# A change to a kernel

A Trainium2 kernel in raw Bass. Each change is traced through the code before it is run; then its result is given, and at the end why.

## The inputs

From the reference program:

~~~python
kernel_name = 'mk_macaron_d2_jaxref_r8_e0b0c8'
~~~

The reference program's inputs, by name, type and shape:

~~~text
L0_attn_x: float32 [4, 512, 128]
L0_attn_wq: float32 [128, 128]
L0_attn_wk: float32 [128, 128]
L0_attn_wv: float32 [128, 128]
L0_attn_out_w: float32 [128, 128]
L0_attn_out_b: float32 [128]
L0_ffn_q_node_w: float32 [15, 128]
L0_ffn_q_node_b: float32 [15]
L0_ffn_q_w1: float32 [16, 128, 64]
L0_ffn_q_b1: float32 [16, 64]
L0_ffn_q_w2: float32 [16, 64, 128]
L0_ffn_q_b2: float32 [16, 128]
L0_ffn_k_node_w: float32 [15, 128]
L0_ffn_k_node_b: float32 [15]
L0_ffn_k_w1: float32 [16, 128, 64]
L0_ffn_k_b1: float32 [16, 64]
L0_ffn_k_w2: float32 [16, 64, 128]
L0_ffn_k_b2: float32 [16, 128]
L0_ffn_v_node_w: float32 [15, 128]
L0_ffn_v_node_b: float32 [15]
L0_ffn_v_w1: float32 [16, 128, 64]
L0_ffn_v_b1: float32 [16, 64]
L0_ffn_v_w2: float32 [16, 64, 128]
L0_ffn_v_b2: float32 [16, 128]
L1_attn_norm_w: float32 [128]
L1_attn_W_in: float32 [128, 512]
L1_attn_conv_w: float32 [256, 4]
L1_attn_conv_b: float32 [256]
L1_attn_W_x: float32 [256, 96]
L1_attn_W_dt: float32 [64, 256]
L1_attn_b_dt: float32 [256]
L1_attn_A_log: float32 [256, 16]
L1_attn_D: float32 [256]
L1_attn_W_out: float32 [256, 128]
L1_ffn_gate_w: float32 [8, 128]
L1_ffn_gate_bias: float32 [8]
L1_ffn_w1: float32 [8, 256, 128]
L1_ffn_w2: float32 [8, 128, 256]
L1_ffn_w3: float32 [8, 256, 128]
L1_ffn_sw1: float32 [256, 128]
L1_ffn_sw2: float32 [128, 256]
L1_ffn_sw3: float32 [256, 128]
~~~

## The kernel

This version passes the check below. Parts that the changes do not touch are left out, as marked.

~~~python
from contextlib import ExitStack
import numpy as np
import concourse.bass as bass
from concourse import mybir
F32 = mybir.dt.float32
F32R = mybir.dt.float32r
BF16 = mybir.dt.bfloat16
ALU = mybir.AluOpType
ACT = mybir.ActivationFunctionType
AX_X = mybir.AxisListType.X
P = 128
T = 512
NT = T // P
BATCHES = 4
PAIRS = BATCHES // 2
LEAVES, LEAF_W, TREES = 16, 64, 3
M1 = LEAVES * LEAF_W // P
STEPS = TREES * M1
EXPERTS, MLPS = 8, 9
MSTEPS = MLPS * 2
HEADS, DH, SLOTS = 16, 8, 6
NSTATE, NHALF = 16, 2
EPS = 1e-5
LEAF_SCALE = float(np.float32(1.0) / np.sqrt(P).astype(np.float32))
HEAD_SCALE = float(1.0 / np.sqrt(np.float32(DH)))
LAYERS = ["ffn", "mha", "ffn", "moe", "mamba", "moe"]
UNITS = [(kind, batch) for kind in LAYERS for batch in range(2)]
COUNT = {kind: sum(1 for u in UNITS if u[0] == kind) for kind in LAYERS}
COUNT["unit"], COUNT["pair"] = len(UNITS), 1
PART_RUNS = [(0, 3, 0), (3, 2, 1), (5, 1, 2)]
QUADS = HEADS // 4
SLOTS_4 = [(0, 0, 4)] + [(qt, h, n) for qt, n in ((1, 2), (2, 1), (3, 1)) for h in range(0, 4, n)]
NS1 = len(SLOTS_4)
STEPS_4 = 2 * NT
NS2 = QUADS * STEPS_4
def heads_plan():
    early, rate = NS1 + 11, 1.5
    jobs = [("slot", n) for n in range(QUADS * NS1)]
    for quad in range(QUADS):
        jobs.insert((quad + 1) * NS1 + quad + 2, ("turn", quad))
    plan = {-1: jobs[:early]}
    for step in range(NS2):
        at = [int(early + rate * (step + n)) for n in range(2)]
        plan[step] = jobs[at[0]:at[1]]
        if step % STEPS_4 == 5 and step > STEPS_4:
            plan[step].append(("rows", step // STEPS_4 - 1))
    plan[NS2] = [("rows", QUADS - 1)]
    return plan
HEADS_PLAN = heads_plan()
HEADS_JOBS = [job for step in sorted(HEADS_PLAN) for job in HEADS_PLAN[step]]
DVE_STAGES = {0: "stats", 2: "rows", 4: "rms", 6: "low", 8: "first", 10: "second", 12: "third",
              14: "fourth", 15: "ranks", 16: "combine", 17: "row"}
POOL_STAGES = {0: "guess", 3: "rms", 8: "exp 0", 9: "exp 1", 10: "exp 2", 11: "exp 3"}
ACT_STAGES = {5: "high", 8: "exp 0"}
PE_STAGES = {4: "turn", 7: "first", 9: "second", 11: "third", 13: "fourth", 18: "weights"}
HEAD_DVE_STAGES = {0: "stats", 2: "rows", 6: "low", 7: "first", 9: "second", 10: "third", 11: "fourth", 12: "k first",
                   14: "k second", 15: "k rest", 16: "k last"}
HEAD_ACT_STAGES = {5: "high", 10: "q 0", 11: "q 1", 12: "q 2", 15: "k 0", 16: "k 1", 17: "k 2"}
HEAD_PE_STAGES = {4: "turn", 7: "first", 9: "second", 12: "k first", 14: "k second"}
FFN_LAG = 7
MOE_LAG = 2
ATTEND_AT = {0: [("values", 0)], 1: [("score", 2), ("turn", 1)], 3: [("turn", 2), ("score", 3)],
             5: [("weigh", 0), ("weigh", 1), ("weigh", 2), ("turn", 3)], 7: [("weigh", 3)]}
EXPS = [f"exp {t}" for t in range(NT)]
HEAD_PARTS = [f"{side} {c}" for side in "qk" for c in range(3)]
HEAD_ROTATIONS = ["first", "second", "k first", "k second"]
HEAD_RESIDUALS = ["third", "fourth", "k rest", "k last"]
HEAD_LAG = 11
def stage_at(table, i, kind):
    late = ("turn", "high", "low")
    if kind == "mha" and table is not POOL_STAGES:
        for own, ahead in ((DVE_STAGES, HEAD_DVE_STAGES), (ACT_STAGES, HEAD_ACT_STAGES), (PE_STAGES, HEAD_PE_STAGES)):
            if table is own:
                return ahead.get(i)
    if kind == "mamba":
        table = {n + 2 * (name in late): name for n, name in table.items() if name in late + ("stats", "rows", "rms", "guess")}
    return table.get(i)
MAX_ROW = SLOTS * DH
class Signal:
    def __init__(self, sem, kind, per, step=1):
        self.sem, self.kind, self.per, self.step = sem, kind, per, step
        self.made = 0
    def by(self, instruction):
        self.made += 1
        instruction.then_inc(self.sem, self.step)
    def at(self, k, i):
        assert 0 <= k * self.per + i and i < self.per and k < COUNT[self.kind]
        return (k * self.per + i + 1) * self.step
    def whole(self):
        assert self.made == self.per * COUNT[self.kind], (self.made, self.per, self.kind)
def program(nc, A, out):
    with ExitStack() as ctx:
        def sb(name, shape, dt=F32, stack=ctx):
            return stack.enter_context(nc.sbuf_tensor(name, shape, dt))
        def sem(name):
            return ctx.enter_context(nc.semaphore(name))
        bank = ctx.enter_context(nc.psum_tensor("bank", [P, 8, T], F32))
        fw1 = [sb(f"fw1_{s}", [P, TREES, M1 * P], F32R) for s in "hl"]
        fw2 = [sb(f"fw2_{s}", [P, TREES, M1, P], F32R) for s in "hl"]
        mw = [sb(f"mw_{s}", [P, MLPS, 6, P], F32R) for s in "hl"]
        aw = [sb(f"aw_{s}", [P, 5, P], F32R) for s in "hl"]
        win = [sb(f"win_{s}", [P, 4, P], F32R) for s in "hl"]
        rw = [sb(f"rw_{s}", [P, 96 + EXPERTS], F32R) for s in "hl"]
        biasw = sb("biasw", [P, TREES * (M1 * P + P)], BF16)
        b1w = biasw[:, 0:TREES * M1 * P].rearrange("p (t n) -> p t n", t=TREES)
        b2w = biasw[:, TREES * M1 * P:].rearrange("p (t n) -> p t n", t=TREES)
        owT = sb("owT", [P, P])
        out_b = sb("out_b", [P, P])
        half = sb("half", [P, NT, EXPERTS])
        euler = sb("euler", [P, NT, EXPERTS])
        wx = sb("wx", [P, NHALF, 96])
        wdt = sb("wdt", [64, NHALF, P])
        wout = sb("wout", [P, NHALF, P])
        taps = sb("taps", [P, 4, P])
        col = sb("col", [P, 20])
        leaf_thr, node_b, norm_w = (col[:, i:i + 1] for i in range(3))
        conv_w = col[:, 5:13].rearrange("p (m c) -> p m c", m=NHALF)
        conv_b, b_dt, d_skip = col[:, 13:15], col[:, 15:17], col[:, 17:19]
        amat = sb("amat", [P, NHALF, NSTATE])
        gate_b = sb("gate_b", [P, EXPERTS])
        tri = sb("tri", [P, EXPERTS, EXPERTS])
        ident = sb("ident", [P, P])
        cbf = sb("cbf", [P, 3, P], BF16)
        identb, mask_qk, mask_kq = cbf[:, 0, :], cbf[:, 1, :], cbf[:, 2, :]
        tree = sb("tree", [96, TREES, P], BF16)
        pick = sb("pick", [96, 32], BF16)
        X = sb("X", [P, 2, NT, P])
        xn = sb("xn", [P, 2, NT, P])
        xT = [sb(f"xT_{s}", [P, 2, T], F32R) for s in "hl"]
        R = sb("R", [P, 2, TREES, T], BF16)
        xm = [R[:, p, 0:2, :].rearrange("p a t -> p (a t)").bitcast(F32).rearrange("p (t d) -> p t d", t=NT)
              for p in range(2)]
        cmp = [R[:, p, 1:3, :].rearrange("p a t -> p (a t)").bitcast(F32)
               .rearrange("p (c t a b) -> p c t a b", c=2, t=NT, a=EXPERTS) for p in range(2)]
        dbit = sb("dbit", [96, T], BF16)
        st = sb("st", [P, NT, 6])
        mv = sb("mv", [P, NT, 2])
        small = sb("small", [P, 8, NT])
        lnv, y0, ve, y2, rstd, gmax, gsum, grec = (small[:, i, :] for i in range(8))
        gbuf = sb("gbuf", [P, 8, NT, EXPERTS])
        glog, gexp, gsc, gbi, grank, gcmb, gr1, gr2 = (gbuf[:, i] for i in range(8))
        cparts = sb("cparts", [P, NT, 96], BF16)
        s = ExitStack()
        stage_fw1 = sb("stage_fw1", [P, TREES, M1 * P], F32, s)
        stage_fw2 = sb("stage_fw2", [P, TREES, M1, P], F32, s)
        stage_b = sb("stage_b", [P, TREES * (M1 * P + P)], F32, s)
        rest_b = sb("rest_b", [P, TREES * (M1 * P + P)], F32, s)
        stage_m8 = sb("stage_m8", [P, 6 * P], F32, s)
        s.close()
        stage_ma, stage_mb = stage_fw1[:].rearrange("p t n -> p (t n)"), stage_fw2[:].rearrange("p t m d -> p (t m d)")
        spare = R[:].rearrange("p a b t -> p (a b t)").bitcast(F32)
        stage_aw, stage_win, stage_rw = spare[:, 0:640], spare[:, 640:1152], spare[:, 1152:1152 + 96 + EXPERTS]
        mwf = [mw[c][:].rearrange("p e n d -> p (e n d)") for c in range(2)]
        HALF_MW = EXPERTS * 3 * P
        splits = [("fw1_in", [fw1[c][:].rearrange("p t n -> p (t n)") for c in range(2)],
                   stage_fw1[:].rearrange("p t n -> p (t n)")),
                  ("fw2_in", [fw2[c][:].rearrange("p t m d -> p (t m d)") for c in range(2)],
                   stage_fw2[:].rearrange("p t m d -> p (t m d)")),
                  ("small_in", [aw[c][:].rearrange("p n d -> p (n d)") for c in range(2)], stage_aw),
                  ("small_in", [win[c][:].rearrange("p n d -> p (n d)") for c in range(2)], stage_win),
                  ("small_in", [rw[c][:] for c in range(2)], stage_rw),
                  ("small_in", [mwf[c][:, 2 * HALF_MW:] for c in range(2)], stage_m8[:]),
                  ("mwa_in", [mwf[c][:, 0:HALF_MW] for c in range(2)], stage_ma),
                  ("mwb_in", [mwf[c][:, HALF_MW:2 * HALF_MW] for c in range(2)], stage_mb)]
        s = ExitStack()
        f_h = [sb(f"f_h{c}", [P, 4, T], F32R, s) for c in "hl"]
        f_q = [sb(f"f_q{c}", [P, T], F32R, s) for c in "hl"]
        f_k = [sb(f"f_k{c}", [P, T], F32R, s) for c in "hl"]
        f_vT = sb("f_vT", [P, T], F32, s)
        f_v = sb("f_v", [P, NT, P], F32, s)
        f_p = sb("f_p", [P, 2, T], F32, s)
        f_pT = sb("f_pT", [P, NT, T], F32, s)
        f_s = sb("f_s", [P, 5, NT], F32, s)
        s.close()
        s = ExitStack()
        m_sl = sb("m_sl", [P, 2, T], F32, s)
        m_t = sb("m_t", [P, 2, T], F32, s)
# ... lines 178 to 196 left out
        def a_rot(p):
            return [xn[:, b].rearrange("p t d -> p (t d)") for b in (p, 1 - p)]
# ... lines 199 to 216 left out
        stack_dram = nc.dram_tensor("stack_dram", [2, 2, P // 2, HEADS // 2, T], BF16, kind="Internal").ap()
        max_dram = nc.dram_tensor("max_dram", [QUADS, 12, T], BF16, kind="Internal").ap()
        signals = []
        def sig(name, kind, per, step=1):
            signals.append(Signal(sem(name), kind, per, step))
            return signals[-1]
# ... lines 223 to 294 left out
        a_rld = sig("a_rld", "pair", 1, 16)
        a_s1 = sig("a_s1", "mha", QUADS * NS1)
        a_m1 = sig("a_m1", "mha", QUADS * NS1)
        a_mpt = sig("a_mpt", "mha", QUADS)
        a_mtr = sig("a_mtr", "mha", QUADS)
        a_mok = sig("a_mok", "mha", QUADS)
# ... lines 301 to 319 left out
        n_bc1 = sig("n_bc1", "mamba", 1)
        n_bcp = sig("n_bcp", "mamba", 1)
        n_mids = sig("n_mids", "mamba", 1)
        n_bcm = sig("n_bcm", "mamba", 1)
        n_dtp = sig("n_dtp", "mamba", 2)
        n_abss = sig("n_abss", "mamba", 2)
        n_us = sig("n_us", "mamba", 1)
        n_lns = sig("n_lns", "mamba", 1)
        n_a1 = sig("n_a1", "mamba", 1)
        n_lows = sig("n_lows", "mamba", 1)
        n_poss = sig("n_poss", "mamba", 2)
        n_dts = sig("n_dts", "mamba", 1)
        n_dtxs = sig("n_dtxs", "mamba", 1)
        n_br = sig("n_br", "mamba", NSTATE)
        n_cr = sig("n_cr", "mamba", NSTATE)
        n_das = sig("n_das", "mamba", 2 * NSTATE)
        n_csc = sig("n_csc", "mamba", NSTATE)
        n_dbs = sig("n_dbs", "mamba", 2 * NSTATE)
        n_scan = sig("n_scan", "mamba", 2 * NSTATE)
        n_hcs = sig("n_hcs", "mamba", 2 * NSTATE)
        n_ya = sig("n_ya", "mamba", 2 * NSTATE)
        n_y = sig("n_y", "mamba", 2)
        n_o = sig("n_o", "mamba", 1)
        kth = [sum(1 for v in UNITS[:u] if v[0] == UNITS[u][0]) for u in range(len(UNITS))]
        NU = len(UNITS)
        def runs_on(u):
            return UNITS[u] in (("ffn", 0), ("moe", 0))
        def done_before(u):
            return 4 * sum(not runs_on(v) for v in range(u))
        def unit_end(eng, j, u):
            if runs_on(u):
                return
            eng.drain().then_inc(unit_done, 1)
            if u < NU - 1:
                eng.wait_ge(unit_done, done_before(u + 1))
            else:
                eng.wait_ge(pair_done, j + 1)
        def job_bank(i):
            return (4, 5, 2, 3)[i % 4] if i < len(HEADS_PLAN[-1]) - 8 else 4 + i % 2
        def flat(ap):
            return ap.rearrange("p a b -> p (a b)")
        numbers = [x.num for x in (unit_done, x_in, x_out, x_next, dve_step)] + [x.sem.num for x in signals]
        assert numbers == list(range(unit_done.num, unit_done.num + len(numbers)))
        block = ctx.enter_context(nc.Block())
        NSMALL = 17
        @block.sync
        def _(sp):
            def load(dst, name, signal, part=slice(None)):
                sp.dma_start(dst, A[name][:, part] if name == "mw" else A[name]).then_inc(arrived[signal], 16)
            load(splits[0][2], "fw1", "fw1_in")
            load(stage_b[:], "bias", "bias_in")
            load(splits[1][2], "fw2", "fw2_in")
            small = [(stage_aw, "aw"), (stage_win, "win"), (stage_rw, "rw")] + \
                    [(t[:], name) for t, name in ((owT, "owT"), (wx, "wx"), (wdt, "wdt"), (wout, "wout"), (col, "col"),
                                                  (amat, "a_log"), (gate_b, "gate_b"), (tri, "tri"), (ident, "ident"),
                                                  (out_b, "out_b"), (cbf, "cbf"), (tree, "tree"), (pick, "pick"))]
            assert len(small) + 1 == NSMALL
            for dst, name in small:
                load(dst, name, "small_in")
            load(stage_m8[:], "mw", "small_in", slice(2 * HALF_MW, None))
            sp.dma_start(X[:, 0], A["x"][0].rearrange("t p d -> p t d")).then_inc(x_first, 16)
            sp.wait_ge(low_done, 1)
            load(stage_ma, "mw", "mwa_in", slice(0, HALF_MW))
            sp.wait_ge(low_done, 2)
            load(stage_mb, "mw", "mwb_in", slice(HALF_MW, 2 * HALF_MW))
            for side, name in enumerate(("q_rows", "k_rows")):
                for odd in range(2):
                    sp.dma_start(stack_dram[side, odd, MAX_ROW:], A[name][:, odd]).then_inc(rows_in, 16)
            sp.wait_ge(rows_in, 64)
            with sp.Fori(0, PAIRS) as j:
                sp.dma_start(X[:, 1], A["x"][bass.ds(j * 2 + 1, 1)].rearrange("o t p d -> p (o t) d")).then_inc(x_in, 16)
                for u, (kind, p) in enumerate(UNITS):
                    k = kth[u]
                    if kind == "mha":
                        if k % 2 == 0:
                            sp.wait_ge(unit_done, done_before(u))
                        else:
                            sp.wait_ge(a_s2.sem, a_s2.at(k - 1, NS2 - 1))
                        sp.wait_ge(a_wr.sem, a_wr.at(k, 11))
# ... lines 399 to 412 left out
                    if u + 1 < NU and UNITS[u + 1][0] == "mha":
# ... lines 414 to 417 left out
                        for side in range(2):
                            sp.wait_ge(a_prt.sem, a_prt.at(k, 3 * side + 2))
                            for slot, n, part in PART_RUNS:
                                for odd in range(2):
                                    src = a_parts[64 * odd:64 * odd + 64]
                                    src = src[:, part:part + 1].to_broadcast([64, n, T]) if side == 0 else src[:, 0:n]
                                    dst = stack_dram[side, odd, DH * slot:DH * (slot + n)]
                                    a_wr.by(sp.dma_start(dst.rearrange("(c d) h t -> (d h) c t", c=n), src))
# ... lines 426 to 439 left out
        def _(pool):
            pool.memset(half[:], -0.5)
            pool.memset(euler[:], float(np.exp(np.float32(1.0))))
            pool.memset(cparts[:], 0.0)
# ... lines 444 to 450 left out
            def prologue(u, stage):
# ... lines 452 to 454 left out
                k = kth[u]
                if stage == "guess":
                    pool.wait_ge(g_var.sem, g_var.at(u, 0))
                    g_rsq.by(nc.gpsimd.tensor_tensor(y0, ve, half[:, :, 0], ALU.pow))
                if stage == "rms" and kind == "mamba":
                    pool.wait_ge(r_var.sem, r_var.at(k, 0))
                    r_rsq.by(nc.gpsimd.tensor_tensor(y0, ve, half[:, :, 0], ALU.pow))
                if stage in EXPS and kind == "moe" and UNITS[u - 1][0] == "moe":
                    t = EXPS.index(stage)
                    pool.wait_ge(e_sub.sem, e_sub.at(k, 0))
                    e_exp.by(nc.gpsimd.tensor_tensor(gexp[:, t], euler[:, t], glog[:, t], ALU.pow))
            def hand_over(u, i):
                if u + 1 < NU:
                    prologue(u + 1, stage_at(POOL_STAGES, i, UNITS[u + 1][0]))
            with pool.Fori(0, PAIRS) as j:
                prologue(0, "guess")
                for u, (kind, p) in enumerate(UNITS):
                    k = kth[u]
                    if kind == "ffn":
                        prologue(u + 1, "guess")
                    if kind == "moe":
                        for i in range(MSTEPS):
# ... lines 477 to 480 left out
                    if kind == "mha":
                        if k % 2 == 0:
                            for odd in (1, 0):
                                other = a_k[64 * (1 - odd):64 * (1 - odd) + 64, odd::2]
                                a_fill.by(nc.gpsimd.memset(other.bitcast(F32), 0.0))
                                pool.wait_ge(a_fill.sem, a_fill.at(0, 1 - odd))
                        prologue(u + 1, "guess")
                        if k % 2 == 0:
                            a_fill.by(nc.gpsimd.memset(a_v[:, :, :, DH:32], 1.0))
# ... lines 490 to 510 left out
        def _(act):
            def arrival(signal):
                act.wait_ge(arrived[signal], 16 * (NSMALL if signal == "small_in" else 1))
            def bias_part(first, src):
                bias_rows = biasw[first:P]
                nc.scalar.activation(bias_rows, src[first:P], ACT.Copy).then_inc(bias_act, 1)
            for n, (signal, dst, src) in enumerate(splits):
# ... lines 518 to 525 left out
                if n == 5:
                    act.wait_ge(bias_dve, 2)
                    bias_part(96, rest_b)
                    nc.scalar.activation(amat[:], amat[:], ACT.Exp).then_inc(amat_done, 1)
                    act.wait_ge(amat_done, 1)
                    nc.scalar.mul(amat[:], amat[:], -1.0).then_inc(amat_done, 1)
            act.wait_ge(split_done, len(splits))
            act.wait_ge(amat_done, 2)
            act.wait_ge(bias_act, 3)
            act.drain().then_inc(setup_done, 1)
            act.wait_ge(setup_done, 3)
            def prologue(j, u, stage):
# ... lines 538 to 541 left out
                if stage == "high":
                    act.wait_ge(g_tr.sem, g_tr.at(u, 0))
                    g_xh.by(act.activation(xT[0][:, p, :], bank[:, 7, :], ACT.Copy,
                                           scale=norm_w if kind == "mamba" else 1.0))
                if stage == "exp 0" and kind == "moe" and UNITS[u - 1][0] != "moe":
                    act.wait_ge(e_sub.sem, e_sub.at(k, 0))
                    for t in range(NT):
                        e_exp.by(act.activation(gexp[:, t], glog[:, t], ACT.Exp))
                if stage in HEAD_PARTS and kind == "mha":
                    side, c = divmod(HEAD_PARTS.index(stage), 3)
                    if c == 0:
                        act.wait_ge(a_rotd.sem, a_rotd.at(k, side))
                    else:
                        act.wait_ge(a_res.sem, a_res.at(k, 2 * side + c - 1))
                    if side == 1 and c == 0:
# ... lines 557 to 590 left out
            def probs(j, k, qt):
                act.wait_ge(f_max.sem, f_max.at(k, qt))
                if qt >= 2:
                    act.wait_ge(f_ptr.sem, f_ptr.at(k, qt - 2))
                f_prob.by(act.activation(f_p[:, qt % 2, :], bank[:, 5, :], ACT.Exp, bias=f_s[:, 1, qt:qt + 1],
                                         scale=LEAF_SCALE, accum_out=f_s[:, 2, qt:qt + 1]))
            def copy_pT(j, k, qt):
                act.wait_ge(f_ptr.sem, f_ptr.at(k, qt))
                f_pok.by(act.activation(f_pT[:, :, qt * P:(qt + 1) * P],
                                        bank[:, 6, :].rearrange("p (t q) -> p t q", t=NT), ACT.Copy))
# ... lines 601 to 618 left out
            def mha(j, u, k):
                hand_over(j, u, 5)
                max_rows(k, 0)
                for s_ in range(NS2):
# ... lines 623 to 626 left out
                        act.wait_ge(a_pv.sem, a_pv.at(k, (s_ - 4) // 2))
                    b = 2 * (s_ % 2)
                    a_e2.by(act.activation(a_p[:, s_ % 4, :, 0:w], bank[:, b:b + 2, 0:w], ACT.Exp))
                    if s_ % 8 == 3 and g >= 1:
                        heads_out(k, g - 1)
                    for job, n in HEADS_PLAN[s_]:
                        if job == "turn":
                            max_rows(k, n)
                    if s_ > HEAD_LAG + 5:
                        hand_over(j, u, s_ - HEAD_LAG)
                heads_out(k, 3)
                act.wait_ge(a_ctr.sem, a_ctr.at(k, 0))
                a_cok.by(act.activation(a_o[:], bank[:, 0, :], ACT.Copy))
            def max_rows(k, quad):
                act.wait_ge(a_mtr.sem, a_mtr.at(k, quad))
                if quad >= 1:
                    act.wait_ge(a_mwr.sem, a_mwr.at(k, quad - 1))
                b = job_bank(HEADS_JOBS.index(("turn", quad)))
                a_mok.by(act.activation(a_mT, bank[0:12, b, 0:T // 2].bitcast(BF16), ACT.Copy))
            def heads_out(k, g):
                act.wait_ge(a_pv.sem, a_pv.at(k, NT * g + NT - 1))
                if g >= 1:
                    act.wait_ge(a_otr.sem, a_otr.at(k, g - 1))
                a_osb.by(act.activation(a_o[:], bank[:, 6, :], ACT.Copy))
            def mamba(j, u, k):
                for m in range(2):
                    act.wait_ge(n_in.sem, n_in.at(k, m))
                    n_xps.by(act.activation(n_xp[:, m, 3:3 + T], bank[:, m, :], ACT.Copy))
                for m in range(2):
                    act.wait_ge(n_in.sem, n_in.at(k, 2 + m))
                    n_sil.by(act.activation(n_sz[:, m, :], bank[:, 2 + m, :], ACT.Silu))
                for m in range(2):
                    if m == 0:
                        act.wait_ge(n_cvs.sem, n_cvs.at(k, 0))
                        n_sil.by(act.activation(n_xc[:, m, :], n_cv[:, m, :], ACT.Silu))
                    else:
                        act.wait_ge(n_cvp.sem, n_cvp.at(k, 0))
                        n_sil.by(act.activation(n_xc[:, m, :], bank[:, 5, :], ACT.Silu, bias=conv_b[:, 1:2]))
                act.activation(lnv, half[:, 0, 0:NT], ACT.Exp)
                act.wait_ge(n_xdb.sem, n_xdb.at(k, 0))
                n_dtc.by(act.activation(n_dtr[:], bank[0:64, 4, :], ACT.Copy))
                n_bc1.by(act.activation(n_bc[64:96], bank[64:96, 4, :], ACT.Copy))
                for m in range(2):
                    act.wait_ge(n_dtp.sem, n_dtp.at(k, m))
                    n_abss.by(act.activation(n_abs[:, m, :], bank[:, m, :], ACT.Abs, bias=b_dt[:, m:m + 1]))
                act.wait_ge(n_abss.sem, n_abss.at(k, 1))
                n_us.by(act.activation(n_u[:], n_abs[:], ACT.Exp, scale=-1.0))
                act.wait_ge(n_us.sem, n_us.at(k, 0))
                n_lns.by(act.activation(n_ln[:], n_u[:], ACT.Ln, bias=1.0))
                for m in range(2):
                    n_poss.by(act.activation(n_pos[:, m, :], bank[:, m, :], ACT.Relu, bias=b_dt[:, m:m + 1]))
                act.wait_ge(n_dts.sem, n_dts.at(k, 0))
                for n in range(NSTATE):
                    for m in range(NHALF):
                        if n >= 1:
                            act.wait_ge(n_scan.sem, n_scan.at(k, 2 * n + m - 2))
                        n_das.by(act.activation(n_da[:, m, :], n_dt[:, m, :], ACT.Exp, scale=amat[:, m, n:n + 1]))
                    act.wait_ge(n_cr.sem, n_cr.at(k, n))
                    if n >= 2:
                        act.wait_ge(n_hcs.sem, n_hcs.at(k, 2 * n - 3))
                    n_csc.by(act.activation(n_cs[:, n % 2, :], bank[:, n % 2, :], ACT.Copy))
                    hand_over(j, u, n)
            def hand_over(j, u, i):
                if u + 1 < NU:
                    prologue(j, u + 1, stage_at(ACT_STAGES, i, UNITS[u + 1][0]))
            with act.Fori(0, PAIRS) as j:
                for stage in ACT_STAGES.values():
                    prologue(j, 0, stage)
                for u, (kind, p) in enumerate(UNITS):
                    {"ffn": ffn, "moe": moe, "mha": mha, "mamba": mamba}[kind](j, u, kth[u])
                    unit_end(act, j, u)
        @block.vector
        def _(dve):
            V = nc.vector
            for n, (_, dst, src) in enumerate(splits):
                dve.wait_ge(split_done, n + 1)
                V.tensor_tensor(dst[1], src, dst[0].bitcast(F32), ALU.subtract).then_inc(low_done, 1)
# ... lines 704 to 707 left out
                if n == 1:
                    dve.wait_ge(bias_act, 2)
                    V.tensor_tensor(rest_b[96:128, :], rest_b[96:128, :], biasw[96:128, :], ALU.subtract) \
                        .then_inc(bias_dve, 1)
            dve.wait_ge(low_done, len(splits))
            dve.wait_ge(bias_dve, 2)
            V.memset(ve, 1.0).then_inc(setup_done, 1)
            dve.wait_ge(setup_done, 3)
            steps = [0]
            def step(j, ins):
                steps[0] += 1
                ins.then_inc(dve_step, 1)
                dve.wait_ge(dve_step, steps[0])
            def newton(j):
                step(j, V.tensor_tensor(y2, y0, y0, ALU.mult))
                step(j, V.tensor_tensor(y2, y2, ve, ALU.mult))
                step(j, V.tensor_scalar(y2, y2, -0.5, 1.5, ALU.mult, ALU.add))
                step(j, V.tensor_tensor(rstd, y2, y0, ALU.mult))
            def stats(j, src):
                for t in range(NT):
                    ins = V.bn_stats(st[:, t, :], src[:, t, :])
                step(j, ins)
                for t in range(NT):
                    ins = V.bn_aggr(mv[:, t, :], st[:, t, :])
                step(j, ins)
            def prologue(j, u, stage):
# ... lines 734 to 736 left out
                k = kth[u]
                if stage == "stats":
                    if u < 2:
                        dve.wait_ge(*((x_first, 16), (x_in, 16))[u])
                    stats(j, X[:, p])
                    g_var.by(V.tensor_scalar(ve, mv[:, :, 1], EPS, None, ALU.add))
                if stage == "rows":
                    dve.wait_ge(g_var.sem, g_var.at(u, 0))
                    dve.wait_ge(g_rsq.sem, g_rsq.at(u, 0))
                    newton(j)
                    for t in range(NT):
                        ins = V.tensor_scalar(xn[:, p, t, :], X[:, p, t, :], mv[:, t, 0:1], rstd[:, t:t + 1],
                                              ALU.subtract, ALU.mult)
                    if kind == "mamba":
                        step(j, ins)
                        stats(j, xn[:, p])
                        step(j, V.tensor_tensor(y2, mv[:, :, 0], mv[:, :, 0], ALU.mult))
                        step(j, V.tensor_tensor(y2, y2, mv[:, :, 1], ALU.add))
                        r_var.by(V.tensor_scalar(ve, y2, EPS, None, ALU.add))
                    else:
                        g_xn.by(ins)
                if stage == "rms" and kind == "mamba":
                    dve.wait_ge(r_rsq.sem, r_rsq.at(k, 0))
                    dve.wait_ge(r_var.sem, r_var.at(k, 0))
                    newton(j)
                    for t in range(NT):
                        ins = V.tensor_scalar(xm[p][:, t, :], xn[:, p, t, :], rstd[:, t:t + 1], None, ALU.mult)
                    g_xn.by(ins)
                if stage == "low":
                    dve.wait_ge(g_xh.sem, g_xh.at(u, 0))
                    g_xl.by(V.scalar_tensor_tensor(xT[1][:, p, :], bank[:, 7, :], norm_w if kind == "mamba" else 1.0,
                                                   xT[0][:, p, :].bitcast(F32), ALU.mult, ALU.subtract))
                if kind == "ffn":
# ... lines 770 to 781 left out
                if kind == "moe":
                    if stage == "first":
                        dve.wait_ge(e_log.sem, e_log.at(k, 0))
                        raw = bank[:, 7, 0:NT * EXPERTS].rearrange("p (t e) -> p t e", t=NT)
                        step(j, V.tensor_reduce(gmax, raw, AX_X, ALU.max))
                        e_sub.by(V.tensor_tensor(glog, raw, per_token(gmax), ALU.subtract))
                    if stage == "fourth":
                        dve.wait_ge(e_exp.sem, e_exp.at(k, NT - 1))
# ... lines 790 to 797 left out
            def per_token(v):
                return v.unsqueeze(2).to_broadcast([P, NT, EXPERTS])
            def scores(j):
                step(j, V.tensor_reduce(gsum, gexp, AX_X, ALU.add))
                step(j, V.reciprocal(grec, gsum))
                step(j, V.tensor_tensor(gsc, gexp, per_token(grec), ALU.mult))
                step(j, V.tensor_tensor(gbi, gsc, gate_b[:].unsqueeze(1).to_broadcast([P, NT, EXPERTS]), ALU.add))
            def ranks(j, cmp):
                full = [P, NT, EXPERTS, EXPERTS]
                other = gbi.unsqueeze(2).to_broadcast(full)
                own = gbi.unsqueeze(3).to_broadcast(full)
                V.tensor_tensor(cmp[:, 0], other, own, ALU.is_gt)
                step(j, V.tensor_tensor(cmp[:, 1], other, own, ALU.is_equal))
                step(j, V.tensor_tensor(cmp[:, 1], cmp[:, 1], tri[:].unsqueeze(1).to_broadcast(full), ALU.mult))
                step(j, V.tensor_tensor(cmp[:, 0], cmp[:, 0], cmp[:, 1], ALU.add))
                step(j, V.tensor_reduce(grank, cmp[:, 0], AX_X, ALU.add))
            def combine(j):
                step(j, V.scalar_tensor_tensor(gcmb, grank, 1.5, gsc, ALU.is_lt, ALU.mult))
                step(j, V.tensor_copy(cparts[:, :, 0:8], gcmb))
                step(j, V.tensor_tensor(gr1, gcmb, cparts[:, :, 0:8], ALU.subtract))
                step(j, V.tensor_copy(cparts[:, :, 32:40], gr1))
                step(j, V.tensor_tensor(gr2, gr1, cparts[:, :, 32:40], ALU.subtract))
                e_prt.by(V.tensor_copy(cparts[:, :, 64:72], gr2))
            def add_rows(j, p, src, scale=1.0):
                return V.scalar_tensor_tensor(flat(X[:, p]), src, scale, flat(X[:, p]), ALU.mult, ALU.add)
# ... lines 823 to 849 left out
            def rows_of_v(k):
                dve.wait_ge(f_vtr.sem, f_vtr.at(k, 0))
                f_vok.by(V.tensor_copy(f_v[:], bank[:, 3, :].rearrange("p (t d) -> p t d", t=NT)))
            def weighted(j, k, p):
                dve.wait_ge(f_prob.sem, f_prob.at(k, 3))
                step(j, V.reciprocal(f_s[:, 3, :], f_s[:, 2, :]))
                step(j, V.tensor_scalar(f_s[:, 4, :], f_s[:, 3, :], 0.5, None, ALU.mult))
                dve.wait_ge(f_pv.sem, f_pv.at(k, NT - 1))
                for qt in range(NT):
                    ins = V.scalar_tensor_tensor(X[:, p, qt, :], bank[:, 4, qt * P:(qt + 1) * P], f_s[:, 4, qt:qt + 1],
                                                 X[:, p, qt, :], ALU.mult, ALU.add)
                step(j, ins)
            def score_max(j, k, qt):
                dve.wait_ge(f_sco.sem, f_sco.at(k, qt))
                step(j, V.tensor_reduce(f_s[:, 0, qt:qt + 1], bank[:, 5, :], AX_X, ALU.max))
                f_max.by(V.tensor_scalar(f_s[:, 1, qt:qt + 1], f_s[:, 0, qt:qt + 1], -LEAF_SCALE, None, ALU.mult))
            def moe(j, u, k, p):
                for i in range(MSTEPS):
# ... lines 868 to 872 left out
                    if e < EXPERTS:
# ... lines 874 to 876 left out
                        m_hs.by(V.tensor_tensor(m_h[:, i % 3, :], m_t[:, i % 2, :], bank[:, 4 + e % 2, :], ALU.mult))
                    else:
                        m_hs.by(V.tensor_tensor(m_h[:, i % 3, :], m_sl[:, i % 2, :], bank[:, 2 + i % 2, :], ALU.mult))
                    if i == 1 and p == 1:
# ... lines 881 to 884 left out
            def mixed(j, k, p):
                dve.wait_ge(m_ytr.sem, m_ytr.at(k, 0))
                m_res.by(add_rows(j, p, bank[:, 7, :], 0.5))
                dve.wait_ge(m_res.sem, m_res.at(k, 0))
            def mha(j, u, k, p):
# ... lines 890 to 893 left out
                hand_over(j, u, 2)
                for n, (job, which) in enumerate(HEADS_PLAN[-1]):
                    head_job(j, k, job, which)
                    if n == 4:
                        hand_over(j, u, 6)
                for s_ in range(NS2):
                    for job, which in HEADS_PLAN[s_]:
                        head_job(j, k, job, which)
                    if s_ >= HEAD_LAG + 7:
# ... lines 903 to 906 left out
            def normalise(j, k, g):
                dve.wait_ge(a_otr.sem, a_otr.at(k, g))
                if g >= 1:
                    dve.wait_ge(a_norm.sem, a_norm.at(k, g - 1))
                src = bank[:, job_bank(HEADS_JOBS.index(("rows", g))), :].rearrange("p (t c w) -> p t c w", t=NT, c=4)
                step(j, V.reciprocal(a_rec[:], src[:, :, :, DH]))
                a_norm.by(V.tensor_tensor(a_rows[:, :, 32 * g:32 * g + 32].rearrange("p t (c d) -> p t c d", d=DH),
                                          src[:, :, :, 0:DH], a_rec[:].unsqueeze(3).to_broadcast([P, NT, 4, DH]),
                                          ALU.mult))
            def rotate(j, k, p, side, c):
                dve.wait_ge(a_rld.sem, a_rld.at(0, 0))
                dve.wait_ge(a_proj.sem, a_proj.at(k, 2 * side + c))
                if side == 1:
                    dve.wait_ge(a_prt.sem, a_prt.at(k, 2))
                full, other = a_rot(p)
                a_took.by(V.scalar_tensor_tensor((full, other)[c], bank[:, 7, :], HEAD_SCALE if side == 0 else 1.0,
                                                 rope[:, c, :], ALU.mult, ALU.mult))
                if c == 1:
                    dve.wait_ge(a_took.sem, a_took.at(k, 2 * side + 1))
                    a_rotd.by(V.tensor_tensor(full, full, other, ALU.add))
            def residual(k, p, side, c):
                dve.wait_ge(a_prt.sem, a_prt.at(k, 3 * side + c))
                a_res.by(V.tensor_tensor(a_rot(p)[0], a_rot(p)[0], a_parts[:, c, :], ALU.subtract))
            def head_job(j, k, job, n):
                if job == "rows":
                    normalise(j, k, n)
                if job == "slot":
                    quad, (qt, h0, nh) = n // NS1, SLOTS_4[n % NS1]
                    w = (qt + 1) * P
                    dve.wait_ge(a_s1.sem, a_s1.at(k, n))
                    src = bank[:, job_bank(HEADS_JOBS.index((job, n))), 0:nh * w].rearrange("p (h w) -> p h w", w=w)
                    a_m1.by(V.tensor_reduce(a_mx[:, quad, qt, h0:h0 + nh], src, AX_X, ALU.max, negate=True))
                    if n % NS1 == NS1 - 1:
                        max_parts(j, k, quad)
            def max_parts(j, k, quad):
                dve.wait_ge(a_m1.sem, a_m1.at(k, quad * NS1 + NS1 - 1))
                step(j, V.tensor_copy(a_mp[:, quad, :, 0, :], a_mx[:, quad]))
                step(j, V.tensor_tensor(a_mr[:], a_mx[:, quad], a_mp[:, quad, :, 0, :], ALU.subtract))
                step(j, V.tensor_copy(a_mp[:, quad, :, 1, :], a_mr[:]))
                step(j, V.tensor_tensor(a_mx[:, quad], a_mr[:], a_mp[:, quad, :, 1, :], ALU.subtract))
                a_mpt.by(V.tensor_copy(a_mp[:, quad, :, 2, :], a_mx[:, quad]))
# ... lines 948 to 1006 left out
            def hand_over(j, u, i):
                if u + 1 < NU:
                    prologue(j, u + 1, stage_at(DVE_STAGES, i, UNITS[u + 1][0]))
# ... lines 1010 to 1017 left out
        def _(pe):
            mm = nc.tensor.matmul
            pe.wait_ge(setup_done, 3)
            def product(dst, w, x, start=True, stop=True):
                mm(dst, w[0], x[0], start=start, stop=False)
                mm(dst, w[0], x[1], start=False, stop=False)
                return mm(dst, w[1], x[0], start=False, stop=stop)
            def xs(p):
                return [xT[0][:, p, :], xT[1][:, p, :]]
            def rows(dst, src, idn):
                for t in range(NT):
                    ins = nc.tensor.transpose(dst(t), src(t), idn)
                return ins
            def back(b, src):
                return rows(lambda t: bank[:, b, t * P:(t + 1) * P], lambda t: src[:, t * P:(t + 1) * P], ident[:])
            def prologue(j, u, stage):
                if u == NU:
# ... lines 1035 to 1037 left out
                if stage == "turn":
                    pe.wait_ge(g_xn.sem, g_xn.at(u, 0))
                    src = xm[p] if kind == "mamba" else xn[:, p]
                    g_tr.by(rows(lambda t: bank[:, 7, t * P:(t + 1) * P], lambda t: src[:, t, :], ident[:]))
                if kind == "ffn":
                    if stage == "first":
# ... lines 1044 to 1052 left out
                if kind == "mha" and stage in HEAD_ROTATIONS:
                    n = HEAD_ROTATIONS.index(stage)
                    if n == 0:
                        pe.wait_ge(g_xl.sem, g_xl.at(u, 0))
                    else:
                        pe.wait_ge(a_took.sem, a_took.at(k, n - 1))
                    a_proj.by(product(bank[:, 7, :], [aw[c][:, n, :] for c in range(2)], xs(p)))
                if kind == "moe":
# ... lines 1061 to 1067 left out
                    if stage == "weights":
                        pe.wait_ge(e_prt.sem, e_prt.at(k, 0))
                        tr = bank[0:96, 7, 0:T // 2].bitcast(BF16)
                        e_tr.by(rows(lambda t: tr[:, t * P:(t + 1) * P], lambda t: cparts[:, t, :], identb))
            def ready(j, u):
                kind, p = UNITS[u]
                pe.wait_ge(g_xl.sem, g_xl.at(u, 0))
            def ffn(j, u, k, p):
# ... lines 1076 to 1106 left out
                if p == 1:
                    attend(j, k, [item for at in sorted(ATTEND_AT) for item in ATTEND_AT[at]])
            def attend(j, k, items):
                for what, qt in items:
                    if what == "values":
                        pe.wait_ge(f_evh.sem, f_evh.at(k, 2))
                        f_vtr.by(back(3, f_vT))
                    else:
                        {"score": score, "turn": turn, "weigh": weigh}[what](j, k, qt)
            def score(j, k, qt):
                if qt == 0:
                    pe.wait_ge(f_evl.sem, f_evl.at(k, 1))
                else:
                    pe.wait_ge(f_prob.sem, f_prob.at(k, qt - 1))
                f_sco.by(product(bank[:, 5, :], [f_q[c][:, qt * P:(qt + 1) * P] for c in range(2)],
                                 [f_k[c][:] for c in range(2)]))
            def turn(j, k, qt):
                pe.wait_ge(f_prob.sem, f_prob.at(k, qt))
                if qt:
                    pe.wait_ge(f_pok.sem, f_pok.at(k, qt - 1))
                f_ptr.by(rows(lambda t: bank[:, 6, t * P:(t + 1) * P],
                              lambda t: f_p[:, qt % 2, t * P:(t + 1) * P], ident[:]))
            def weigh(j, k, qt):
                pe.wait_ge(f_pok.sem, f_pok.at(k, qt))
                pe.wait_ge(f_vok.sem, f_vok.at(k, 0))
                for kt in range(NT):
                    ins = mm(bank[:, 4, qt * P:(qt + 1) * P], f_pT[:, kt, qt * P:(qt + 1) * P], f_v[:, kt, :],
                             start=kt == 0, stop=kt == NT - 1)
                f_pv.by(ins)
# ... lines 1136 to 1167 left out
            def rows_of_y(k):
                pe.wait_ge(m_y.sem, m_y.at(k, 0))
                m_ytr.by(back(7, m_yT))
            def mha(j, u, k, p):
# ... lines 1172 to 1178 left out
                rows_of_half(k, 0)
                for n, (job, which) in enumerate(HEADS_PLAN[-1]):
                    head_job(k, job, which)
                    if n == 1:
                        hand_over(j, u, 4)
                for s_ in range(NS2 + 3):
                    if s_ < NS2:
# ... lines 1186 to 1189 left out
                        if s_ >= 2:
                            pe.wait_ge(a_e2.sem, a_e2.at(k, s_ - 2))
                        for n in range(2):
                            h = 4 * g + 2 * pair + n
                            b = 2 * (s_ % 2) + n
                            mm(bank[:, b, 0:w], a_k[:, h, kt * P:(kt + 1) * P], a_q[:, h // 2, kt * P:T],
                               start=True, stop=False)
                            ins = mm(bank[:, b, 0:P], identb, mask_kq, start=False, stop=True)
                        a_s2.by(ins)
                        for job, which in HEADS_PLAN[s_]:
                            head_job(k, job, which)
                    if s_ >= 3 and s_ % 2 == 1:
                        q_ = (s_ - 3) // 2
                        g, kt = divmod(q_, NT)
                        pe.wait_ge(a_e2.sem, a_e2.at(k, 2 * q_ + 1))
                        if kt == 0 and g >= 1:
                            pe.wait_ge(a_osb.sem, a_osb.at(k, g - 1))
                        if q_ == 0:
                            pe.wait_ge(a_vok.sem, a_vok.at(k, 0))
                            pe.wait_ge(a_fill.sem, a_fill.at(0, 2))
                        for c in range(4):
                            ring = (2 * q_ + c // 2) % 4
                            ins = mm(bank[32 * c:32 * c + 32, 6, kt * P:T], a_v[:, kt, 4 * g + c, :],
                                     a_p[:, ring, c % 2, 0:T - kt * P], start=kt == 0, stop=kt == NT - 1)
                        a_pv.by(ins)
                    if s_ > HEAD_LAG + 6:
                        hand_over(j, u, s_ - HEAD_LAG)
                head_job(k, "rows", QUADS - 1)
                pe.wait_ge(a_norm.sem, a_norm.at(k, 3))
                a_ctr.by(rows(lambda t: bank[:, 0, t * P:(t + 1) * P], lambda t: a_rows[:, t, :], ident[:]))
                pe.wait_ge(a_cok.sem, a_cok.at(k, 0))
                for t in range(NT):
                    ins = mm(bank[:, 2, t * P:(t + 1) * P], a_o[:, t * P:(t + 1) * P], owT[:], start=True, stop=True)
                a_out.by(ins)
            def rows_of_half(k, n):
                pe.wait_ge(a_ldq[n].sem, a_ldq[n].at(k, 0))
                pe.wait_ge(a_ldk[n].sem, a_ldk[n].at(k, 1))
            def bank_free(k, i):
                if i < len(HEADS_PLAN[-1]) - 8:
                    i -= 2
                if i >= 2:
                    job, n = HEADS_JOBS[i - 2]
                    signal = {"slot": a_m1, "turn": a_mok, "rows": a_norm}[job]
                    pe.wait_ge(signal.sem, signal.at(k, n))
            def head_job(k, job, n):
                i = HEADS_JOBS.index((job, n))
                b = job_bank(i)
                bank_free(k, i)
                if job == "slot":
                    quad, (qt, h0, nh) = n // NS1, SLOTS_4[n % NS1]
                    if quad == 2 and n % NS1 == 0:
                        rows_of_half(k, 1)
                    w = (qt + 1) * P
                    for c in range(nh):
                        h = 4 * quad + h0 + c
                        mm(bank[:, b, c * w:(c + 1) * w], a_q[:, h // 2, qt * P:(qt + 1) * P], a_k[:, h, 0:w],
                           start=True, stop=False)
                        ins = mm(bank[:, b, c * w + qt * P:(c + 1) * w], identb, mask_qk, start=False, stop=True)
                    a_s1.by(ins)
                if job == "turn":
                    pe.wait_ge(a_mpt.sem, a_mpt.at(k, n))
                    tr = bank[0:12, b, 0:T // 2].bitcast(BF16)
                    a_mtr.by(rows(lambda t: tr[:, t * P:(t + 1) * P], lambda t: flat(a_mp[:, n, t]), identb))
                if job == "rows":
                    pe.wait_ge(a_osb.sem, a_osb.at(k, n))
                    a_otr.by(back(b, a_o))
            def mamba(j, u, k, p):
                x = xs(p)
                ready(j, u)
                for n in range(4):
                    n_in.by(product(bank[:, n, :], [win[c][:, n, :] for c in range(2)], x))
                pe.wait_ge(n_xps.sem, n_xps.at(k, 1))
                pe.wait_ge(n_fill.sem, n_fill.at(k, 0))
                for c in range(4):
                    ins = mm(bank[:, 5, :], taps[:, c, :], n_xp[:, 1, c:c + T], start=c == 0, stop=c == 3)
                n_cvp.by(ins)
                for m in range(2):
# ... lines 1267 to 1298 left out
            def hand_over(j, u, i):
                if u + 1 < NU:
                    prologue(j, u + 1, stage_at(PE_STAGES, i, UNITS[u + 1][0]))
# ... lines 1302 to 1309 left out
def constants():
    f, half = np.float32, P // 2
    pos = np.arange(T, dtype=f)
    freqs = (f(1.0) / f(10000.0) ** (np.arange(half, dtype=f) / f(half))).astype(f)
    angle = pos[:, None] * freqs[None, :]
    sin, cos = np.sin(angle).astype(f).T, np.cos(angle).astype(f).T
# ... lines 1316 to 1323 left out
    for leaf in range(LEAVES):
        node = leaf + LEAVES - 1
        while node:
            up = (node - 1) // 2
            path[up, leaf] = 1 if node == 2 * up + 2 else -1
            path[LEAVES - 1, leaf] += node == 2 * up + 1
            node = up
# ... lines 1331 to 1346 left out
    def parts(v):
        got = []
        for _ in range(3):
            got.append(v.astype(bf).astype(f))
            v = v - got[-1]
        return got
# ... lines 1353 to 1360 left out
    for n, part in enumerate(parts(-slopes[:, None] * pos[None, :])):
        q_rows[9 + n] = part
        k_rows[9 + n] = 1
    def by_parity(rows):
        return rows.reshape(16, HEADS // 2, 2, T).transpose(0, 2, 1, 3).astype(bf)
    return {"rope": rope, "ident": eye, "tri": tri,
            "cbf": np.stack([eye, mask_qk, mask_kq], 1).astype(bf), "tree": tree.astype(bf), "bias": big,
            "pick": pick.astype(bf), "q_rows": by_parity(q_rows), "k_rows": by_parity(k_rows)}, thr
def layouts(a):
# ... lines 1370 to 1372 left out
    def zeros(*shape):
        return np.zeros(shape, f)
# ... lines 1375 to 1392 left out
    for e in range(MLPS):
        w1, w2, w3 = (a[f"L1_ffn_w{n}"][e] if e < EXPERTS else a[f"L1_ffn_sw{n}"] for n in (1, 2, 3))
        mw[:, e, 0:2] = w1.T.reshape(P, 2, P)
        mw[:, e, 2:4] = w3.T.reshape(P, 2, P)
# ... lines 1397 to 1412 left out
    d.update(fw1=fw1.reshape(P, -1), fw2=fw2.reshape(P, -1), bias=bias, rw=rw, col=col, mw=mw.reshape(P, -1))
    d["aw"], d["win"] = d["aw"].reshape(P, -1), d["win"].reshape(P, -1)
    return d
def kernel(**inputs):
# ... lines 1417 to 1422 left out
    for name, a in layouts({n: _np.asarray(v) for n, v in inputs.items()}).items():
        a = _np.ascontiguousarray(a)
        arrays[f"in_{name}_dram"] = a
        args[name] = nc.dram_tensor(f"in_{name}_dram", a.shape, _mybir.dt.from_np(a.dtype), kind="ExternalInput").ap()
    out = nc.dram_tensor("out_dram", (BATCHES, NT, P, P), F32, kind="ExternalOutput").ap()
# ... lines 1428 to 1431 left out
~~~

## The check

Each version is built for the chip and then run in the instruction-level simulator with its race detector on. The run must end, and the outputs must be finite and agree with the reference within bounds. A version can fail by a data race, a semaphore race, a deadlock, NaN or inf, wrong values, a read of memory that it has not written, or a refusal by the build. The simulator fills memory that was never written with NaN and refuses most reads of bytes that still belong to an earlier tile. The race detector takes semaphore waits and drains, with what follows from them, as order. Queue order serves between TensorE's matmuls and transposes, except in the row-tile case below; on another engine it does not order a compute instruction's write after an earlier compute instruction's read, whatever the distance. It also counts as data races, when nothing orders them, two engines on one PSUM bank and 32-partition quadrant, reads included; two matmuls from different row tiles of one tiling mode into one bank and quadrant; and two Pool instructions in which different Q7 cores both read or both write the same 16 partitions, the cores being counted from each operand's start partition. A wait on an engine's compute instruction covers its earlier compute instructions. Most reads of SBUF or PSUM bytes last written under another tensor's name are refused, padding included.

## Change 1, to the kernel above

~~~diff
--- before.py
+++ after.py
@@ -34,7 +34,7 @@
 STEPS_4 = 2 * NT
 NS2 = QUADS * STEPS_4
 def heads_plan():
-    early, rate = NS1 + 11, 1.5
+    early, rate = NS1 + 13, 1.5
     jobs = [("slot", n) for n in range(QUADS * NS1)]
     for quad in range(QUADS):
         jobs.insert((quad + 1) * NS1 + quad + 2, ("turn", quad))
~~~

### Trace

1. The diff has one hunk. In `heads_plan()`, `early` changes from `NS1 + 11` to `NS1 + 13`, and the rate stays 1.5. This moves the cuts of `HEADS_PLAN`, so it touches `len(HEADS_PLAN[-1])`, `job_bank`, `bank_free`, PSUM banks 2 to 5, and the waits on `a_m1`, `a_mok` and `a_norm`. No tensor, shape or signal count changes.

2. Constants. `SLOTS_4` has 1 + 2 + 4 + 4 = 11 entries, so NS1 = 11, and `early` goes from 22 to 24. NS2 = 32. The job list starts as 44 slots. Turns go in at 13, 25, 37, and 49, the last of which appends at 47. Index 13 is turn 0, index 14 is slot 13, index 15 is slot 14, index 17 is slot 16.

3. Do all jobs still run once? `plan[0]` = jobs[24:25], `plan[1]` = jobs[25:27], and step 15 = jobs[46:48]. Later slices are empty. The "rows" jobs at steps 13, 21, 29 and 32 are unchanged. Every `a_s1`, `a_m1` and `a_mok` count holds, so `whole()` stays satisfied.

4. Bank map. `job_bank` uses `(4, 5, 2, 3)[i % 4]` while `i < len(HEADS_PLAN[-1]) - 8`. The limit was 14 and is now 16. Jobs 12 to 15 formerly used banks 4, 5, 4, 5. They now use 4, 5, 2, 3, and jobs 16 and 17 use 4 and 5.

5. Do the extra uses of banks 2 and 3 collide with the main scores? Step 1 writes banks `2 * (s_ % 2) + n` = 2 and 3. Before it, PE runs job 23, whose `bank_free` waits for job 21, a slot, through `a_m1`. A wait on a DVE instruction covers its earlier ones, so the reads of jobs 14 and 15 are finished. That place is closed by `pe.wait_ge(signal.sem, signal.at(k, n))`.

6. Reuse within the four-bank ring: for i = 14, `i -= 2` gives 12, then `HEADS_JOBS[i - 2]` is job 10, the previous user of bank 2. For i = 15 it is job 11, of bank 3. Both are slots, so both reads are covered.

7. Reuse at the seam: i = 16 is not below 16, so it waits for job 14. Bank 4 was last used by job 12, a slot read by DVE. Job 14's reduce is later on DVE, so its `a_m1` covers job 12.

8. At i = 17, is bank 5 free? Its last user is job 13, which is turn 0. PE writes the transposed maxima there, and the reader is ScalarE: `a_mok.by(act.activation(a_mT, bank[0:12, b, 0:T // 2].bitcast(BF16), ACT.Copy))` with b = 5. Job 17 waits for job 15, a slot, so the wait is on `a_m1` at n = 14. That is a DVE increment and says nothing direct of ScalarE's read.

9. Does another path order it? `max_parts` on DVE waits only for `a_m1` and its own steps. The slot reduces wait only for `a_s1`, which PE makes. DVE's `hand_over(j, u, 6)` comes after n = 4, and its wait on `g_xh` concerns ACT's "high" stage, which `hand_over(j, u, 5)` issues before `max_rows(k, 0)`. PE's `hand_over` at n = 1 comes before the turn. `rows_of_half(k, 1)` is met only at quad 2, slot 22, index 24. Between PE jobs 13 and 17 the waits are for jobs 10, 11, 14 and 15, all slots. None of them asks for `a_mok` of turn 0.

10. Compare the old numbers: limit 14 made job 15 the next user of bank 5, and it waited for job 13, giving exactly the `a_mok` wait. The new limit loses that wait. Job 17 is slot 16: quad 1, remainder 5, qt = 2, w = 384, and its matmuls write all 128 partitions of bank 5, columns 0 to 383. ScalarE reads partitions 0 to 11, fp32 columns 0 to 255. The bytes overlap, in the same bank and quadrant. The Trainium skill's PSUM page calls a TensorE write beside a ScalarE read in one bank and quadrant a collision and asks for a semaphore guard.

11. Later turns: turn 1 at 25 is on bank 5, and job 27 waits for job 25 through `a_mok`. Turns 2 and 3 likewise precede the user two places on, the inserted rows jobs counted in the index. On ACT, turn 1 runs at step 1, before PE's job 27 at step 2 needs it, so no cycle appears. Some waits in `mha` are left out, at the head of the function and at each step's head; none lies inside the printed early loop over `head_job`.

12. Forecast: the unordered pair is ScalarE's read of turn 0 in bank 5 against TensorE's write of job 17. It exists in every schedule as a missing order, even if timing usually separates the two. The race detector should report it; no deadlock or count fault ranks ahead.

Verdict before the run: it fails with a data race (chance of passing: 4 in 100).

### Result

The version failed with a data race.

~~~text
PsumBankConflict: PSUM bank conflict (core 0): PE WRITE(bank) and the earlier Activation READ(bank) both use PSUM bank 5, partitions 0-31, and nothing orders them: the earlier instruction is Activation instruction #94 and engine PE is only synchronized with Activation instructions through #93.
Prior Instruction I-956 : ACT Activation wait:S[a_mtr]>=1 out=[dt.bfloat16@R_set+2560:[[3072, 12], [1, 512]]] in=[dt.bfloat16@bank_set+5120:[[8192, 12], [1, 512]], 0, 1, 0] func=ActivationFunctionType.Copy  update:S[a_mok]++1
Current Instruction I-5144 :  PE Matmult wait:S[a_m1]>=15 out=[dt.float32@bank_set+2560:[[4096, 128], [1, 384]]] in=[dt.bfloat16@a_k_set+3072:[[8192, 128], [1, 384]], dt.bfloat16@a_q_set+1792:[[4096, 128], [1, 128]]] start_tensor_calc=True stop_tensor_calc=False tile_size=(128, 128) tile_position=(0, 0) 
~~~

## Trying a fix

Step 8 found this: I-956 is turn 0's a_mok copy from bank 5, Activation #94. I-5144 is job 17's write, which waits only for a_m1 >= 15. The repair makes jobs 16 and 17 wait on jobs 12 and 13, their banks' last users, by moving the seam in bank_free.

~~~diff
--- before.py
+++ after.py
@@ -1226,5 +1226,5 @@
                 pe.wait_ge(a_ldk[n].sem, a_ldk[n].at(k, 1))
             def bank_free(k, i):
-                if i < len(HEADS_PLAN[-1]) - 8:
+                if i < len(HEADS_PLAN[-1]) - 6:
                     i -= 2
                 if i >= 2:
~~~

Jobs 16 and 17 now look back four places, so job 17 waits for a_mok of turn 0; job 18 again looks back two, to job 16 in bank 4. Jobs 14 and 15 stay guarded before step 1 through job 23's wait for job 21. ScalarE needs nothing later from TensorE for turn 0, so a cycle is unlikely. Slot 22 is job 23, so rows_of_half(k, 1) now falls in the early loop; left-out load waits are the remaining risk. Chance of passing: 88 in 100.

The patched version passed the check.

The pass confirms that the moved seam orders turn 0's bank and that `rows_of_half(k, 1)` at job 23 does no harm; the left-out load waits were named only as a risk. The patched version was not run on a chip. The patch cures the fault, keeps `early` at `NS1 + 13`, and adds no more order than the ring needs. Job 17 can no longer overlap ScalarE's copy.

## Why change 1 failed

The deciding rule comes from the Trainium skill's PSUM page: a TensorE write and a ScalarE read on one bank and quadrant must be ordered. The page reports a hardware error and mostly wrong reads when they overlap, so a chip can give wrong results whenever timing lets them meet. Before the change, job 15 was the next user of turn 0's bank, and its two-job look-back gave the `a_mok` wait.

The trace in hindsight. The forecast was right. Step 8 decided it, by finding that job 17's wait is an `a_m1` and not an `a_mok`; step 9 closed the other paths, and step 10 showed that the two share bank and quadrant. Step 9 is false in one place: "slot 22, index 24". Slots from 13 on stand one place later until turn 1 at 25, so slot 22 is index 23; that is still after job 17, so the finding stands. Step 11 admits waits left out at the head of `mha`; the message settles that none orders this pair. The patched version passed with the later cut of the job list kept.

To carry over. When a change moves the job at which a four-bank PSUM ring becomes a two-bank one, recompute for each job at the seam who last read its bank, and on which engine. A look-back of two jobs can land on another engine's signal and miss that reader.
